# A change to a kernel

A Trainium2 kernel in Tile for eight cores. Each change is traced through the code before it is run; then its result is given, and at the end why.

## The inputs

From the reference program:

~~~python
kernel_name = 'mk_cond_resid_d2_seqx_r2_f8fc12'
~~~

The reference program's inputs, by name, type and shape, before any split over the cores:

~~~text
x: bfloat16 [4, 1024, 512]
cond_2048: bfloat16 [4, 1024]
L0_cond_W_in: bfloat16 [2048, 512]
L0_cond_W_conv: bfloat16 [1024, 1, 4]
L0_cond_b_conv: bfloat16 [1024]
L0_cond_ln_g: bfloat16 [1024]
L0_cond_ln_b: bfloat16 [1024]
L0_cond_W_xproj: bfloat16 [48, 1024]
L0_cond_W_dt: bfloat16 [16, 16]
L0_cond_b_dt: bfloat16 [16]
L0_cond_A_log: bfloat16 [16]
L0_cond_D: bfloat16 [1024]
L0_cond_W_out: bfloat16 [512, 1024]
L1_cond_q_weight: bfloat16 [512, 512]
L1_cond_k_weight: bfloat16 [512, 512]
L1_cond_v_weight: bfloat16 [512, 512]
L1_cond_w_weight: bfloat16 [512, 512]
L1_cond_u_weight: bfloat16 [512, 512]
~~~

## The kernel

This version passes the check below. Parts that the changes do not touch are left out, as marked.

~~~python
from concourse import mybir, bass
from concourse.libnrt import PhysicalAddress
from concourse.kernels.custom_comms.subchip_allgather import plan
from concourse.kernels.custom_comms.operand import DstId, remote_transfer
dt = mybir.dt
A = mybir.AluOpType
AF = mybir.ActivationFunctionType
BF, FH, F32 = dt.bfloat16, dt.float16, dt.float32
NCH = 8
def input_shard_spec():
    ba = ("core_a", "core_b")
    return {
        "x": (ba, None, None),
        "cond_2048": (ba, None),
        "L0_cond_W_conv": ("hbm", None, None),
        "L0_cond_b_conv": ("hbm",),
        "L0_cond_ln_g": ("hbm",),
        "L0_cond_ln_b": ("hbm",),
# ... lines 19 to 25 stand in the diff
        pa = PhysicalAddress.from_phys(w.dst)
        cc.remote_dma_fused([
            remote_transfer(
# ... lines 29 to 35 stand in the diff
def kernel(tc, ins, outs):
    nc = tc.nc
    V, S, G, T, Y = nc.vector, nc.scalar, nc.gpsimd, nc.tensor, nc.sync
    x, cond = ins["x"], ins["cond_2048"]
    W_in = ins["L0_cond_W_in"]
    pid = nc.partition_id()
    par = pid % 2
    sc_dram = nc.dram_tensor("lim_scratch", [NCH, 2, 16, 128], FH)
    gath = [nc.dram_tensor(f"gath{j}", [8 * 128 * 512], BF) for j in range(4)]
    import contextlib
    with contextlib.ExitStack() as st:
        ec = st.enter_context
        cst = ec(tc.sbuf_pool(name="cst", bufs=1))
        natp = ec(tc.sbuf_pool(name="natp", bufs=3))
        wk2 = ec(tc.sbuf_pool(name="wk2", bufs=2))
        wk3 = ec(tc.sbuf_pool(name="wk3", bufs=3))
# ... lines 52 to 62 stand in the diff
        tri = cst.tile([128, 128], BF, name="tri")
        onesb = cst.tile([128, 128], BF, name="onesb")
        G.memset(idf[:], 1.0)
        G.affine_select(out=idf[:], in_=idf[:], compare_op=A.is_equal, fill=0.0, base=0, pattern=[[-1, 128]], channel_multiplier=1)
        V.tensor_copy(idb[:], idf[:])
        G.memset(onesb[:], 1.0)
        G.affine_select(out=tri[:], in_=onesb[:], compare_op=A.is_ge, fill=0.0, base=0, pattern=[[1, 128]], channel_multiplier=-1)
        idh = cst.tile([128, 128], FH, name="idh")
        V.tensor_copy(idh[:], idf[:])
        zer = cst.tile([64, 128], F32, name="zer")
        V.memset(zer[:], 0.0)
        lneg = cst.tile([128, 128], FH, name="lneg")
        lpos = cst.tile([128, 128], FH, name="lpos")
        V.memset(lneg[:], -1.0)
        V.memset(lpos[:], 2.0)
        phalf = cst.tile([128, 32], F32, name="phalf")
# ... lines 79 to 85 stand in the diff
        for q in range(2):
            n = natp.tile([128, 4, 512], BF, tag="nat", name="win_nat")
            Y.dma_start(out=n[:], in_=W_in[bass.ds(q * 1024 + par * 512, 512), :].rearrange("(m p) k -> p m k", p=128))
            win_nat.append(n)
        rows = cst.tile([24, 128], BF, name="rows")
        Y.dma_start(out=rows[0:4, :], in_=cond[0, bass.ds(par * 512, 512)].rearrange("(m p) -> m p", p=128))
        Y.dma_start(out=rows[4:8, :], in_=ins["L0_cond_b_conv"].rearrange("(m p) -> m p", p=128))
        Y.dma_start(out=rows[8:12, :], in_=ins["L0_cond_ln_g"].rearrange("(m p) -> m p", p=128))
        Y.dma_start(out=rows[12:16, :], in_=ins["L0_cond_ln_b"].rearrange("(m p) -> m p", p=128))
        Y.dma_start(out=rows[16:20, :], in_=cond[0, 512:1024].rearrange("(m p) -> m p", p=128))
        Y.dma_start(out=rows[20:24, :], in_=cond[0, 0:512].rearrange("(m p) -> m p", p=128))
        wcv_b = cst.tile([128, 4, 4], BF, name="wcv_b")
        Y.dma_start(out=wcv_b[:], in_=ins["L0_cond_W_conv"].rearrange("(m p) o j -> p m (o j)", p=128))
        wx_nat = cst.tile([48, 512], BF, name="wx_nat")
        Y.dma_start(out=wx_nat[:], in_=ins["L0_cond_W_xproj"][:, :])
        wxd_nat = cst.tile([16, 512], BF, name="wxd_nat")
        Y.dma_start(out=wxd_nat[:], in_=ins["L0_cond_W_xproj"][32:48, :])
        wdt_nat = cst.tile([16, 16], BF, name="wdt_nat")
        Y.dma_start(out=wdt_nat[:], in_=ins["L0_cond_W_dt"][:, :])
        gbb = cst.tile([64, 512], BF, name="gbb")
        V.memset(gbb[:], 0.0)
        D_bc = cst.tile([128, 512], BF, name="D_bc")
        for r in range(2):
            Y.dma_start(out=gbb[32 * r:32 * r + 1, :], in_=ins["L0_cond_ln_g"][:].unsqueeze(0))
            Y.dma_start(out=gbb[32 * r + 1:32 * r + 2, :], in_=ins["L0_cond_ln_b"][:].unsqueeze(0))
        al_bc = cst.tile([128, 16], BF, name="al_bc")
# ... lines 112 to 119 stand in the diff
        ps = mm_ps("cols_ps", BF, 1024)
        T.transpose(ps[:, 0:24], rows[:], idb[0:24, 0:24])
        cols = cst.tile([128, 24], F32, name="cols")
        V.tensor_copy(cols[:], ps[:, 0:24])
        te, bc, gc, bcol, s2c, s1c = (cols[:, 4 * i:4 * i + 4] for i in range(6))
        s1sq = cst.tile([128, 4], BF, name="s1sq")
        V.tensor_tensor(s1sq[:], s1c, s1c, A.mult)
        wcv = cst.tile([128, 4, 4], F32, name="wcv")
        V.tensor_copy(wcv[:], wcv_b[:])
        diag = cst.tile([128, 4, 4, 128], BF, name="diag")
        for m in range(4):
            for j in range(4):
                G.tensor_scalar(diag[:, m, j], idb[:], wcv[:, m, j:j + 1], None, A.mult)
        dg = cst.tile([128, 4, 128], BF, name="dg")
        for m in range(4):
            V.tensor_scalar(dg[:, m], idb[:], gc[:, m:m + 1], None, A.mult)
# ... lines 136 to 140 left out
        for q in range(2):
            for k in range(4):
                ps = mm_ps("wT", BF, 1024)
                for m in range(4):
                    T.transpose(ps[:, m * 128:m * 128 + 128], win_nat[q][:, m, k * 128:k * 128 + 128], idb[:])
                (V.tensor_copy if k % 2 else S.copy)(winT[:, k, q * 512:q * 512 + 512], ps[:, 0:512])
        wdtT_ps = mm_ps("wdtT", BF, 1024)
        T.transpose(wdtT_ps[0:16, 0:16], wdt_nat[:], idb[0:16, 0:16])
# ... lines 149 to 151 left out
        ps = mm_ps("wxT_ps", BF, 1024)
        for m in range(4):
            T.transpose(ps[:, m * 32:m * 32 + 32], wx_nat[0:32, m * 128:m * 128 + 128], idb[0:32, 0:32])
        V.tensor_copy(wxT[:, :, 0:32], ps[:, 0:128].rearrange("p (m j) -> p m j", m=4))
        ps = mm_ps("wxd_ps")
# ... lines 157 to 171 left out
        est0 = wk2.tile([128, 206], F32, tag="est0", name="est0")
        ps = mm_ps("csum")
        for m in range(4):
            T.matmul(ps[:, 0:100], onesb[:], WW[:, m], start=(m == 0), stop=(m == 3))
        V.tensor_copy(est0[:, 106:206], ps[:, 0:100])
        Anc = cst.tile([128, 16], F32, name="Anc")
        cs = cst.tile([128, 100], F32, name="cs")
        xr_prev = [None]
        chunk = [dict() for _ in range(NCH)]
# ... lines 181 to 186 stand in the diff
                for c in range(2):
                    T.transpose(ps[:, k * 256 + c * 128:k * 256 + c * 128 + 128], x_sb[j][:, c, k * 128:k * 128 + 128], idb[:])
            S.copy(xT[:], ps[:].rearrange("p (k t) -> p k t", k=4))
            xr = wk2.tile([128, 4, 259], BF, tag="xr", name="xr")
            if j == 0:
                V.memset(xr[:, :, 0:3], 0.0)
            else:
                G.tensor_copy(xr[:, :, 0:3], xr_prev[0][:, :, 256:259])
            xr_prev[0] = xr
            yield
            for m in range(4):
                ps = mm_ps("xr_ps")
                for k in range(4):
                    T.matmul(ps[:, 0:256], winT[:, k, m * 128:m * 128 + 128], xT[:, k], start=(k == 0), stop=(k == 3))
                S.activation(xr[:, m, 3:259], ps[:, 0:256], AF.Identity, bias=te[:, m:m + 1])
                yield
            xc = wk2.tile([128, 4, 256], BF, tag="xc", name="xc")
            for m in range(4):
                ps = mm_ps("cv_ps")
                for jj in range(4):
                    T.matmul(ps[:, 0:256], diag[:, m, jj], xr[:, m, jj:jj + 256], start=(jj == 0), stop=(jj == 3))
                S.activation(xc[:, m], ps[:, 0:256], AF.Silu, bias=bc[:, m:m + 1])
# ... lines 209 to 211 left out
            S.activation(sq[:], xc[:], AF.Square)
            yield
            es = est0 if j == 0 else wk2.tile([128, 106], F32, tag="est", name="est")
            for c in range(2):
                ps = mm_ps("st_ps")
                for m in range(4):
                    T.matmul(ps[:, 0:51], xc[:, m, c * 128:c * 128 + 128], WW[:, m, 0:51], start=(m == 0), stop=(m == 3))
                for m in range(4):
                    T.matmul(ps[:, 51:53], sq[:, m, c * 128:c * 128 + 128], Wsq[:, m], start=(m == 0), stop=(m == 3))
# ... lines 221 to 227 stand in the diff
                if m == 1:
                    cc.wait_inc(sem_st[j], 8, acquire=[est_r[j][:]])
                ps = mm_ps("g_ps")
                for k in range(4):
                    T.matmul(ps[:, 0:256], winT[:, k, 512 + m * 128:512 + m * 128 + 128], xT[:, k], start=(k == 0), stop=(k == 3))
                S.activation(sg[:, m], ps[:, 0:256], AF.Silu)
                yield
            B["sg"] = sg
        def stage_a2(j):
            B = blk[j]
            er = est_r[j]
            if j == 0:
                G.tensor_tensor(cs[:], er[:, 106:206], B["es"][:, 106:206], A.add)
                G.tensor_tensor(cs[:, 83:99], cs[:, 83:99], bdt_bc[:], A.add)
                S.activation(Anc[:], al_bc[:], AF.Tanh)
                G.tensor_scalar(Anc[:], Anc[:], -0.01, None, A.mult)
            E = V if j == 0 else G
            stt = wk2.tile([128, 2, 53], F32, tag="stt", name="stt")
            E.tensor_tensor(stt[:].rearrange("p c k -> p (c k)"), er[:, 0:106], B["es"][:, 0:106], A.add)
            w = wk2.tile([128, 12, 2], F32, tag="stw", name="stw")
            mu, var, rstd, n2, t1, t2, nm = (w[:, i] for i in range(7))
            pre = wk2.tile([128, 4, 2, 32], F32, tag="pre", name="pre")
            G.memset(pre[:], 1.0)
            E.tensor_scalar(mu, stt[:, :, 48], 1.0 / 1024, None, A.mult)
            E.tensor_tensor(t1, mu, mu, A.mult)
            E.tensor_scalar(var, stt[:, :, 51], 1.0 / 1024, 1e-5, A.mult, A.add)
            E.tensor_tensor(var, var, t1, A.subtract)
            E.tensor_scalar(var, var, 1e-5, None, A.max)
            G.tensor_tensor(rstd, var, nhalf[:, 0:2], A.pow)
# ... lines 257 to 260 left out
            E.tensor_tensor(t2, t2, stt[:, :, 52], A.add)
            E.tensor_tensor(t1, mu, stt[:, :, 49], A.mult)
            E.tensor_scalar(t1, t1, -2.0, None, A.mult)
            E.tensor_tensor(t2, t2, t1, A.add)
# ... lines 265 to 268 left out
            E.tensor_tensor(t2, t2, t1, A.add)
            E.tensor_tensor(t2, t2, rstd, A.mult)
            E.tensor_scalar(t2, t2, cs[:, 99:100], None, A.add)
            E.tensor_scalar(t2, t2, 0.0, 1.0, A.max, A.min)
            G.tensor_tensor(nm, t2, phalf[:, 0:2], A.pow)
            yield
            for c in range(2):
# ... lines 276 to 281 left out
                E.tensor_tensor(p0, p0, cb3, A.add)
# ... lines 283 to 285 left out
            S.activation(pre[:, 2], pre[:, 2], AF.Tanh)
            for c in range(2):
                E.tensor_tensor(pre[:, 2, c, 0:16], pre[:, 2, c, 0:16], Anc[:], A.mult)
            E.tensor_scalar(pre[:, 2], pre[:, 2], 1.0, None, A.add)
            yield
            yield
            ps = mm_ps("prT_ps")
            for i in range(4):
                T.transpose(ps[0:64, i * 128:i * 128 + 128], pre[:, i].rearrange("p c d -> p (c d)"), idf[:])
            rw = wk2.tile([48, 128], FH, tag="rw", name="rw")
            bca = wk2.tile([48, 3, 128], F32, tag="bca", name="bca")
            S.copy(bca[:], ps[0:48, 0:384].rearrange("p (i t) -> p i t", i=3))
            S.copy(rw[:], ps[0:48, 384:512])
            bT, cT, aT = (bca[:, i] for i in range(3))
            yield
            Pp = wk2.tile([48, 128], F32, tag="Pp", name="Pp")
            rP = wk2.tile([48, 128], F32, tag="rP", name="rP")
            V.tensor_tensor_scan(Pp[:], aT, zer[0:48, :], 1.0, A.mult, A.add)
            V.reciprocal(rP[:], Pp[:])
            bdP = wk2.tile([48, 128], F32, tag="bdP", name="bdP")
            V.tensor_tensor(bdP[:], bT, rP[:], A.mult)
            pk = wk2.tile([48, 2, 128], FH, tag="pk", name="pk")
            V.tensor_scalar(pk[:, 0], rP[:], 10.0, None, A.mult)
            V.tensor_tensor(pk[:, 1], cT, Pp[:], A.mult)
            bdb = wk2.tile([48, 128], FH, tag="bdb", name="bdb")
            G.tensor_copy(bdb[:], bdP[:])
            for c in range(2):
                Y.dma_start(out=sc_dram[2 * j + c].rearrange("k d t -> d k t"), in_=pk[32 * c:32 * c + 16])
            pe = wk2.tile([48, 48], F32, tag="pe", name="pe")
            G.tensor_scalar(pe[:], idf[0:48, 0:48], Pp[:, 127:128], None, A.mult)
            yield
            ps2 = mm_ps("bd_ps")
            T.transpose(ps2[:, 0:48], bdP[:], idf[0:48, 0:48])
            T.matmul(ps2[:, 64:112], onesf[0:48, :], pe[:], start=True, stop=True)
            nbd = wk2.tile([128, 48], F32, tag="nbd", name="nbd")
            S.mul(nbd[:], ps2[:, 0:48], -1.0)
            Pe = wk2.tile([128, 48], F32, tag="Pe", name="Pe")
            S.copy(Pe[:], ps2[:, 64:112])
            for c in range(2):
                C = chunk[2 * j + c]
                C["Pe"], C["nbd"] = Pe[:, 32 * c:32 * c + 16], nbd[:, 32 * c:32 * c + 16]
                C["bdb"], C["cP"], C["rw"], C["rstd"] = bdb[32 * c:32 * c + 16], pk[32 * c:32 * c + 16, 1], rw[32 * c:32 * c + 2], rstd[:, c:c + 1]
            yield
        def stage_a3(ci):
            C, c = chunk[ci], ci % 2
            xc = blk[ci // 2]["xc"]
            LR = wk2.tile([128, 512], FH, tag="LR", name="LR")
            for q in range(4):
                Y.dma_start(out=LR[32 * q:32 * q + 1, :], in_=sc_dram[ci, 0:1, 4 * q:4 * q + 4].rearrange("k d t -> k (d t)"))
            C["LR"] = LR
            Tc = wk2.tile([128, 16, 128], FH, tag="Tc", name="Tc")
            for h in range(2):
                E = V if ci == 0 and h else G
                E.tensor_tensor(Tc[:, h * 8:h * 8 + 8], tri[:].unsqueeze(1).to_broadcast([128, 8, 128]), C["nbd"][:, h * 8:h * 8 + 8].unsqueeze(2).to_broadcast([128, 8, 128]), A.mult)
            C["T"] = Tc
            yield
            ps = mm_ps("xn_ps")
            for m in range(4):
                T.matmul(ps[:, m * 128:m * 128 + 128], xc[:, m, c * 128:c * 128 + 128], dg[:, m], start=(m == 0), stop=False, skip_group_check=True)
            T.matmul(ps[:], C["rw"], gb[32 * c:32 * c + 2, :], start=False, stop=True, skip_group_check=True)
            xn = wk3.tile([128, 512], FH, tag="xn", name="xn")
            S.activation(xn[:], ps[:], AF.Copy, scale=C["rstd"])
            C["xn"] = xn
            yield
            ps2 = mm_ps("M_ps")
            T.matmul(ps2[:, 0:128], C["bdb"], C["cP"], start=True, stop=True)
            MT = wk3.tile([128, 128], FH, tag="MT", name="MT")
            S.copy(MT[:], ps2[:, 0:128])
            G.tensor_tensor(MT[:], MT[:], tri[:], A.mult)
            C["MT"] = MT
            xnD = wk3.tile([128, 512], FH, tag="xnD", name="xnD")
            G.tensor_tensor(xnD[:], xn[:], D_bc[:], A.mult)
            C["xnD"] = xnD
            yield
            Cb = wk2.tile([128, 16, 128], FH, tag="Cb", name="Cb")
            Y.dma_start(out=Cb[:], in_=sc_dram[ci, 1].partition_broadcast(128))
            C["Cb"] = Cb
# ... lines 363 to 366 left out
        U = [dict() for _ in range(64)]
        grp = [dict() for _ in range(16)]
        def unit(u):
            return u // 8, (u // 4) % 2, (u // 2) % 2, u % 2
        def scan_prep(u):
            ci, g, hh, dh = unit(u)
            C, R = chunk[ci], grp[u // 4]
            if u % 4 == 0:
                R["lo"] = wk2.tile([128, 2, 16, 128], FH, tag="lo", name="lo")
                R["kk"] = wk2.tile([128, 2, 16, 128], FH, tag="kk", name="kk")
            ht = g * 2 + hh
            ps = psv.tile([128, 1024], F32, tag="pv", name="pv")
# ... lines 379 to 389 stand in the diff
            for q in range(2):
                r = 32 * (dh * 2 + q)
                T.matmul(ps[:, q * 512:q * 512 + 512], lpos[r:r + 1, :], chunk[ci]["LR"][r:r + 1, :], start=False, stop=True, skip_group_check=True, tile_position=(r, 0))
        def scan_e(u):
            ci, g, hh, dh = unit(u)
            e = grp[u // 4]["lo"][:, hh, dh * 8:dh * 8 + 8, 0]
            V.scalar_tensor_tensor(e, qs[g][:, hh, dh * 8:dh * 8 + 8], -10.0, e, A.add, A.max)
        def scan_h0(u):
            ci, g, hh, dh = unit(u)
            e = grp[u // 4]["lo"][:, hh, dh * 8:dh * 8 + 8, 0]
            h0 = U[u]["ps"][:].rearrange("p (d t) -> p d t", d=8)[:, :, 0]
            V.tensor_tensor(h0, e, h0, A.min)
        def scan_run(u):
            ci, g, hh, dh = unit(u)
            R = grp[u // 4]
            V.tensor_tensor_scan(R["kk"][:, hh, dh * 8:dh * 8 + 8].rearrange("p d t -> p (d t)"), R["lo"][:, hh, dh * 8:dh * 8 + 8].rearrange("p d t -> p (d t)"), U[u]["ps"][:], 0.0, A.max, A.min)
        def grp_state(n, hh):
            ci, g = n // 2, n % 2
            R = grp[n]
            G.tensor_tensor(qs[g][:, hh], R["kk"][:, hh, :, 127], R["lo"][:, hh, :, 127], A.subtract)
            G.tensor_tensor(qs[g][:, hh], qs[g][:, hh], chunk[ci]["Pe"], A.mult)
        def grp_ck(n, hh, E):
            kk = grp[n]["kk"]
            E.tensor_tensor(kk[:, hh], kk[:, hh], chunk[n // 2]["Cb"][:], A.mult)
        def grp_sum(n, half):
            ci, g = n // 2, n % 2
            R, C = grp[n], chunk[ci]
            if half == 0:
                R["y"] = mm_ps("yps", F32, 512)
            yo = R["y"][:, 0:256].rearrange("p (h t) -> p h t", h=2)
            if half:
                for hh in range(2):
                    hs = slice((g * 2 + hh) * 128, (g * 2 + hh) * 128 + 128)
                    T.matmul(yo[:, hh], C["xn"][:, hs], C["MT"][:], start=False, stop=False, skip_group_check=True)
                    T.matmul(yo[:, hh], C["xnD"][:, hs], idh[:], start=False, stop=False, skip_group_check=True)
# ... lines 425 to 442 stand in the diff
            for k in range(n):
                ps = mm_ps("wT", BF, 1024)
                for m in range(4):
                    T.transpose(ps[:, m * 128:m * 128 + 128], nat[:, m, k * 128:k * 128 + 128], idb[:])
                (V.tensor_copy if k % 2 and E is V else S.copy)(dst[:, k], ps[:, 0:512])
                yield
        def l1_weights():
            W_out = ins["L0_cond_W_out"]
            for hf in range(2):
                n = natp.tile([128, 4, 512], BF, tag="nat", name="wo_nat")
                Y.dma_start(out=n[:], in_=W_out[:, bass.ds(par * 512 if hf == 0 else 512 - par * 512, 512)].rearrange("(m p) k -> p m k", p=128))
                yield from transpose_w(woT[:, hf * 4:hf * 4 + 4], n, 4, V)
            yield from kqv_weights()
        def kqv_weights():
            for nm in "kvq":
                i = "kquvw".index(nm)
                n = natp.tile([128, 4, 512], BF, tag="nat", name=f"nat_{nm}")
                Y.dma_start(out=n[:], in_=ins[f"L1_cond_{nm}_weight"].rearrange("(m p) k -> p m k", p=128))
                WT[nm] = cst.tile([128, 4, 512], BF, name=f"W{nm}T")[:]
                yield from transpose_w(WT[nm], n, 4, S)
                ws = natp.tile([128, 4, 512], BF, tag="nat", name="ws")
                for h in range(2):
                    S.activation(ws[:, 2 * h:2 * h + 2], WT[nm][:, 2 * h:2 * h + 2], AF.Square)
                    yield
                ps = mm_ps("ss_ps")
# ... lines 468 to 470 left out
                S.copy(ss[:, i], ps[:, 0:4])
# ... lines 472 to 474 left out
        def demod(nm, i):
            G.tensor_scalar(ss[:, i], ss[:, i], 1e-8, None, A.add)
            G.tensor_tensor(dc[:, i], ss[:, i], nhalf[:, 0:4], A.pow)
            if nm == "q":
                G.tensor_tensor(dc[:, i], dc[:, i], dc[:, 0], A.mult)
                G.tensor_scalar(dc[:, i], dc[:, i], 32.0 ** -0.5, None, A.mult)
            if nm == "v":
                G.tensor_tensor(dc[:, i], dc[:, i], s2c, A.mult)
        ss = cst.tile([128, 5, 4], F32, name="ss")
        dc = cst.tile([128, 5, 4], F32, name="dc")
        def late_weights():
            late = cst.tile([128, 2, 4, 512], BF, tag="winT", name="late")
            WT["w"], WT["vu"] = late[:, 0], late[:, 1]
            yield from weights("wuV", G)
        def weights(names, E):
            for nm in names:
                if nm == "V":
                    n = natp.tile([128, 4, 512], BF, tag="nat", name="nat_V")
                    Y.dma_start(out=n[:], in_=ins["L1_cond_v_weight"].rearrange("(m p) k -> p m k", p=128))
                    yield
                    for m in range(4):
                        G.tensor_scalar(n[:, m], n[:, m], dc[:, 3, m:m + 1], None, A.mult)
                    yield
# ... lines 498 to 505 stand in the diff
                n = natp.tile([128, 4, 512], BF, tag="nat", name=f"nat_{nm}")
                Y.dma_start(out=n[:], in_=ins[f"L1_cond_{nm}_weight"].rearrange("(m p) k -> p m k", p=128))
                yield
                ws = natp.tile([128, 4, 512], BF, tag="nat", name="ws")
                si = 1 if nm in "wu" else 0
                for hm in range(2):
                    E.tensor_tensor(ws[:, 2 * hm:2 * hm + 2], n[:, 2 * hm:2 * hm + 2], s_bc[:, si].unsqueeze(1).to_broadcast([128, 2, 512]), A.mult)
                    yield
                for m in range(4):
                    S.activation(ws[:, m], ws[:, m], AF.Square, accum_out=ss[:, i, m:m + 1])
                    yield
                demod(nm, i)
                yield
                for m in range(4):
                    E.tensor_scalar(n[:, m], n[:, m], dc[:, i, m:m + 1], None, A.mult)
                yield
# ... lines 522 to 541 stand in the diff
            bs = wk2.tile([128, 6], F32, tag="bs", name="bs")
            ba = wk2.tile([128, 4], F32, tag="ba", name="ba")
            V.bn_stats(bs[:], x1s[:])
            V.bn_aggr(ba[:, 0:2], bs[:])
            yield
# ... lines 547 to 622 stand in the diff
        run(stage_a(0))
        run(stage_a2(0))
# ... lines 625 to 632 stand in the diff
            jobs.append([16 * (j - 1), 1, stage_a2(j)])
# ... lines 634 to 676 stand in the diff
~~~

## The check

Each version is built for the chip and then run in the instruction-level simulator with its race detector on. The run must end, and the outputs must be finite and agree with the reference within bounds. A version can fail by a data race, a semaphore race, a deadlock, NaN or inf, wrong values, a read of memory that it has not written, or a refusal by the build. The simulator fills memory that was never written with NaN and refuses most reads of bytes that still belong to an earlier tile. Tile gives a tile its slot at its first write; tiles of one tag take their slots in the order in which the code first writes them, while other ready work may be reordered; a deadlock over slots is found when the kernel is built.

## Change 1, to the kernel above

~~~diff
--- before.py
+++ after.py
@@ -19,7 +19,7 @@
         "L0_cond_D": ("hbm",),
         "L0_cond_W_xproj": (None, "hbm"),
     }
-def pair_send(tc, cc, sem, out, in_):
+def pair_send(tc, cc, sem, out, src):
     for arm in tc.SwitchCoreId([mybir.EngineType.Pool], n=128):
         me = plan(2, arm.node_id_4 & 1)[arm.pa.phys]
         (w,) = [w for w in me.writes if w.dst != me.phys]
@@ -29,7 +29,7 @@
                 dst_ids=[DstId(rid=pa.rid, pnc=pa.pnc)],
                 dma_engine_mask=w.engines,
                 remote_sem=sem.sem,
-                src=in_,
+                src=src(me.rank),
                 dst=out,
             )
         ])
@@ -52,11 +52,15 @@
         psv = ec(tc.psum_pool(name="psv", bufs=3))
         psm = ec(tc.psum_pool(name="psm", bufs=2))
         est_r = [cst.tile([128, 206 if j == 0 else 106], F32, name=f"est_r{j}") for j in range(4)]
-        yx = [cst.tile([128, 4, 128], BF, name=f"yx{c}") for c in range(NCH)]
-        shared = [t[:] for t in est_r] + [t[:] for t in yx] + [g[:] for g in gath]
+        yx = [cst.tile([128, 4, 128], BF, name=f"yx{c}") for c in range(4)]
+        kvx = [cst.tile([128, 2, 512], BF, name=f"kvx{c}") for c in range(4)]
+        shared = [t[:] for t in est_r] + [t[:] for t in yx] + [t[:] for t in kvx] + [g[:] for g in gath]
         cc = ec(tc.collective(replica_groups=[list(range(8))], shared_outs=shared, sems=16))
-        sem_st, sem_y, sem_o = cc.sems[0:4], cc.sems[4:12], cc.sems[12:16]
+        sem_st, sem_y, sem_kv, sem_o = (cc.sems[4 * i:4 * i + 4] for i in range(4))
+        mode = {"tail": False}
         def mm_ps(name="mm", dtype=F32, n=512):
+            if mode["tail"]:
+                return psv.tile([128, 2 * n], dtype, tag="pv", name=name)
             return psm.tile([128, n], dtype, tag="mm", name=name)
         idf = cst.tile([128, 128], F32, name="idf")
         idb = cst.tile([128, 128], BF, name="idb")
@@ -79,7 +83,8 @@
         nhalf = cst.tile([128, 32], F32, name="nhalf")
         V.memset(phalf[:], 0.5)
         V.memset(nhalf[:], -0.5)
-        x_sb = [cst.tile([128, 2, 512], BF, name=f"x_sb{j}") for j in range(4)]
+        x_sb = [wk2.tile([128, 2, 512], BF, tag="x_sb", name="x_sb")]
+        xo = [cst.tile([128, 512], BF, name=f"xo{j}") for j in range(4)]
         xv = x[0].rearrange("(j c p) f -> j p c f", p=128, c=2)
         Y.dma_start(out=x_sb[0][:], in_=xv[0])
         win_nat = []
@@ -112,8 +117,8 @@
         bdt_bc = cst.tile([128, 16], BF, name="bdt_bc")
         Y.dma_start(out=al_bc[:], in_=ins["L0_cond_A_log"][:].partition_broadcast(128))
         Y.dma_start(out=bdt_bc[:], in_=ins["L0_cond_b_dt"][:].partition_broadcast(128))
-        for j in range(1, 4):
-            Y.dma_start(out=x_sb[j][:], in_=xv[j])
+        x_sb.append(wk2.tile([128, 2, 512], BF, tag="x_sb", name="x_sb"))
+        Y.dma_start(out=x_sb[1][:], in_=xv[1])
         Y.dma_start(out=D_bc[:], in_=ins["L0_cond_D"][:].partition_broadcast(128))
         s_bc = cst.tile([128, 2, 512], BF, name="s_bc")
         Y.dma_start(out=s_bc[:], in_=cond[0].rearrange("(a k) -> a k", a=2).partition_broadcast(128))
@@ -181,6 +186,10 @@
         blk = [dict() for _ in range(4)]
         def stage_a(j):
             B = blk[j]
+            if j > 1:
+                x_sb.append(wk2.tile([128, 2, 512], BF, tag="x_sb", name="x_sb"))
+                Y.dma_start(out=x_sb[j][:], in_=xv[j])
+                yield
             xT = cst.tile([128, 4, 256], BF, tag="xT", name="xT")
             ps = mm_ps("xT_ps", BF, 1024)
             for k in range(4):
@@ -221,7 +230,7 @@
                 S.copy(es[:, c * 53:c * 53 + 53], ps[:, 0:53])
                 yield
             B["es"] = es
-            pair_send(tc, cc, sem_st[j], est_r[j][:], es[:])
+            pair_send(tc, cc, sem_st[j], est_r[j][:], lambda r: es[:])
             yield
             sg = wk3.tile([128, 4, 256], BF, tag="sg", name="sg")
             for m in range(4):
@@ -379,11 +388,17 @@
             for q in range(2):
                 d0 = dh * 8 + q * 4
                 T.matmul(ps[:, q * 512:q * 512 + 512], C["xn"][:, ht * 128:ht * 128 + 128], C["T"][:, d0:d0 + 4], start=True, stop=False)
+            U[u]["ps"] = ps
+        def scan_lo(u):
+            ci, g, hh, dh = unit(u)
+            C, R, ps = chunk[ci], grp[u // 4], U[u]["ps"]
             for q in range(2):
                 r = 32 * (dh * 2 + q)
                 T.matmul(ps[:, q * 512:q * 512 + 512], lneg[r:r + 1, :], C["LR"][r:r + 1, :], start=False, stop=True, tile_position=(r, 0))
+        def scan_evac(u):
+            ci, g, hh, dh = unit(u)
+            R, ps = grp[u // 4], U[u]["ps"]
             S.copy(R["lo"][:, hh, dh * 8:dh * 8 + 8], ps[:].rearrange("p (d t) -> p d t", d=8))
-            U[u]["ps"] = ps
         def scan_hi(u):
             ci, g, hh, dh = unit(u)
             ps = U[u]["ps"]
@@ -425,18 +440,22 @@
             for d in range(half * 8, half * 8 + 8):
                 T.matmul(yo, idh[:], R["kk"][:, :, d], start=(d == 0), stop=(d == 15), skip_group_check=True)
             if half:
-                if g == 0:
-                    C["yg"] = wk2.tile([128, 4, 128], BF, tag="yg", name="yg")
+                if n % 4 == 0:
+                    pair[n // 4]["yg"] = wk2.tile([128, 2, 4, 128], BF, tag="yg", name="yg")
                 R["ys"] = wk2.tile([128, 2, 128], FH, tag="ys", name="ys")
                 S.copy(R["ys"][:], yo)
         def grp_gate(n):
             ci, g = n // 2, n % 2
             C, tt = chunk[ci], (ci % 2) * 128
-            V.tensor_tensor(C["yg"][:, 2 * g:2 * g + 2], grp[n]["ys"][:], blk[ci // 2]["sg"][:, 2 * g:2 * g + 2, tt:tt + 128], A.mult)
-        def y_send(ci):
-            pair_send(tc, cc, sem_y[ci], yx[ci][:], chunk[ci]["yg"][:])
-        def y_wait(ci):
-            cc.wait_inc(sem_y[ci], 8, acquire=[yx[ci][:]])
+            V.tensor_tensor(pair[n // 4]["yg"][:, ci % 2, 2 * g:2 * g + 2], grp[n]["ys"][:], blk[ci // 2]["sg"][:, 2 * g:2 * g + 2, tt:tt + 128], A.mult)
+        def y_send(j):
+            yg = pair[j]["yg"]
+            pair_send(tc, cc, sem_y[j], yx[j][:], lambda r: yg[:, 1 - r])
+            yo = wk2.tile([128, 4, 128], BF, tag="yo", name="yo")
+            G.tensor_copy(yo[:], yg[:, bass.ds(par, 1)].rearrange("p o m t -> p (o m) t"))
+            pair[j]["yo"] = yo
+        def y_wait(j):
+            cc.wait_inc(sem_y[j], 8, acquire=[yx[j][:]])
         woT = cst.tile([128, 8, 512], BF, name="woT")
         WT = {}
         def transpose_w(dst, nat, n, E):
@@ -498,8 +517,8 @@
                     for ik in range(4):
                         ps = mm_ps("wvu")
                         for om in range(4):
-                            T.matmul(ps[:], n[:, om, ik * 128:ik * 128 + 128], WT["u"][:, om], start=(om == 0), stop=(om == 3))
-                        S.copy(WT["vu"][:, ik], ps[:])
+                            T.matmul(ps[:, 0:512], n[:, om, ik * 128:ik * 128 + 128], WT["u"][:, om], start=(om == 0), stop=(om == 3))
+                        S.copy(WT["vu"][:, ik], ps[:, 0:512])
                         yield
                     continue
                 i = "kquvw".index(nm)
@@ -522,20 +541,19 @@
                 if nm not in WT:
                     WT[nm] = (natp.tile([128, 4, 512], BF, tag="nat", name="WuT") if nm == "u" else cst.tile([128, 4, 512], BF, name=f"W{nm}T"))[:]
                 yield from transpose_w(WT[nm], n, 4, E)
-        KT = cst.tile([128, 4, 1024], BF, name="KT")
-        VV = cst.tile([128, 8, 512], BF, name="VV")
+        pair = [dict() for _ in range(4)]
+        kvs = [cst.tile([128, 2, 512], BF, name=f"kvs{j}") for j in range(4)]
         QT = cst.tile([128, 4, 512], BF, name="QT")
         xq = cst.tile([128, 4, 4, 128], BF, name="xq")
-        pair = [dict() for _ in range(4)]
-        def stage_c(ci):
-            j, c = ci // 2, ci % 2
-            C = chunk[ci]
-            xs = x_sb[j][:, c]
-            ps = mm_ps("op")
-            T.matmul(ps[:], idb[:], xs, start=True, stop=False)
+        def stage_c(j):
+            xs = xo[j][:]
+            Y.dma_start(out=xs, in_=x[0, bass.ds(j * 256 + par * 128, 128), :])
+            yield
+            ps = mm_ps("op")[:, 0:512]
+            T.matmul(ps, idb[:], xs, start=True, stop=False)
             for k in range(8):
-                T.matmul(ps[:], (C["yg"] if k < 4 else yx[ci])[:, k % 4], woT[:, k], start=False, stop=(k == 7))
-            S.copy(xs, ps[:])
+                T.matmul(ps, (pair[j]["yo"] if k < 4 else yx[j])[:, k % 4], woT[:, k], start=False, stop=(k == 7))
+            S.copy(xs, ps)
             yield
             x1s = wk2.tile([128, 512], BF, tag="x1s", name="x1s")
             V.tensor_tensor(x1s[:], xs, s_bc[:, 0], A.mult)
@@ -547,76 +565,124 @@
             G.tensor_scalar(ba[:, 2:3], ba[:, 1:2], 1e-5, None, A.add)
             G.tensor_tensor(ba[:, 2:3], ba[:, 2:3], nhalf[:, 0:1], A.pow)
             yield
-            yield
             V.tensor_scalar(x1s[:], x1s[:], ba[:, 0:1], ba[:, 2:3], A.subtract, A.mult)
             yield
-            if c == 0:
-                pair[j]["xhT"] = wk2.tile([128, 4, 2, 128], BF, tag="xhT", name="xhT")
-            xhT = pair[j]["xhT"]
             ps = mm_ps("xh_ps", BF, 1024)
             for k in range(4):
                 T.transpose(ps[:, k * 128:k * 128 + 128], x1s[:, k * 128:k * 128 + 128], idb[:])
-            S.copy(xhT[:, :, c], ps[:, 0:512].rearrange("p (k t) -> p k t", k=4))
-            yield
-            ps = mm_ps("k_ps")
+            S.copy(xq[:, j], ps[:, 0:512].rearrange("p (k t) -> p k t", k=4))
+            yield
+            ps = mm_ps("k_ps")[:, 0:512]
             for o in range(4):
                 for k in range(4):
-                    T.matmul(ps[:, o * 128:o * 128 + 128], WT["k"][:, k, o * 128:o * 128 + 128], xhT[:, k, c], start=(k == 0), stop=(k == 3))
-            S.copy(KT[:, :, ci * 128:ci * 128 + 128], ps[:].rearrange("p (o t) -> p o t", o=4))
-            yield
-            ps = mm_ps("v_ps")
+                    T.matmul(ps[:, o * 128:o * 128 + 128], WT["k"][:, k, o * 128:o * 128 + 128], xq[:, j, k], start=(k == 0), stop=(k == 3))
+            S.copy(kvs[j][:, 0], ps)
+            yield
+            ps = mm_ps("v_ps")[:, 0:512]
             for k in range(4):
-                T.matmul(ps[:], xhT[:, k, c], WT["v"][:, k], start=(k == 0), stop=(k == 3))
-            S.copy(VV[:, ci], ps[:])
-            yield
-            if c == 1:
-                G.tensor_copy(xq[:, j], xhT[:, :, bass.ds(par, 1), :].rearrange("p k o t -> p k (o t)"))
-                yield
-                ps = mm_ps("q_ps")
-                for o in range(4):
-                    for k in range(4):
-                        T.matmul(ps[:, o * 128:o * 128 + 128], WT["q"][:, k, o * 128:o * 128 + 128], xq[:, j, k], start=(k == 0), stop=(k == 3))
-                for o in range(4):
-                    S.mul(QT[:, o, j * 128:j * 128 + 128], ps[:, o * 128:o * 128 + 128], dc[:, 1, o:o + 1])
-                yield
-        def stage_d():
-            at = natp.tile([128, 4, 512], BF, tag="nat", name="at")
+                T.matmul(ps, xq[:, j, k], WT["v"][:, k], start=(k == 0), stop=(k == 3))
+            S.copy(kvs[j][:, 1], ps)
+            yield
+            pair_send(tc, cc, sem_kv[j], kvx[j][:], lambda r: kvs[j][:])
+            ps = mm_ps("q_ps")[:, 0:512]
+            for o in range(4):
+                for k in range(4):
+                    T.matmul(ps[:, o * 128:o * 128 + 128], WT["q"][:, k, o * 128:o * 128 + 128], xq[:, j, k], start=(k == 0), stop=(k == 3))
+            for o in range(4):
+                S.mul(QT[:, o, j * 128:j * 128 + 128], ps[:, o * 128:o * 128 + 128], dc[:, 1, o:o + 1])
+            yield
+            cc.wait_inc(sem_kv[j], 8, acquire=[kvx[j][:]])
+            yield
+        at = [None]
+        acc = [dict() for _ in range(4)]
+        tiles = [t for j in range(4) for t in (kvs[j], kvx[j])]
+        def ex_tile(i):
+            return wk2.tile([128, 1024], BF, tag="kk" if i % 2 else "lo", name="ex")
+        def unit_rows(g, hp, kt, nq, first, last):
+            st_ = {}
+            def sc():
+                st_["ps"] = ps = psv.tile([128, 1024], F32, tag="pv", name="sc")
+                for hh in range(2):
+                    h = hp * 2 + hh
+                    T.matmul(ps[:, hh * 512:hh * 512 + nq], tiles[kt][32 * h:32 * h + 32, 0, g * 128:g * 128 + 128], QT[32 * h:32 * h + 32, g, 0:nq], start=True, stop=True, tile_position=(32 * h, 0))
+            def ex():
+                st_["ex"] = e = ex_tile(hp)
+                S.activation(e[:].rearrange("p (h q) -> p h q", h=2)[:, :, 0:nq], st_["ps"][:].rearrange("p (h q) -> p h q", h=2)[:, :, 0:nq], AF.Exp)
+            def av():
+                if first:
+                    acc[g]["po"], acc[g]["pd"] = psm.tile([128, 512], F32, tag="mm", name="po"), psm.tile([128, 512], F32, tag="mm", name="pd")
+                for hh in range(2):
+                    h = hp * 2 + hh
+                    e = st_["ex"][:, hh * 512:hh * 512 + nq]
+                    s0, s1 = kt == kt0[0], kt == kt0[1]
+                    T.matmul(acc[g]["po"][32 * h:32 * h + 32, 0:nq], tiles[kt][:, 1, g * 128 + 32 * h:g * 128 + 32 * h + 32], e, start=s0, stop=s1, tile_position=(0, 32 * h))
+                    T.matmul(acc[g]["pd"][32 * h:32 * h + 32, 0:nq], onesb[:, 0:32], e, start=s0, stop=s1, tile_position=(0, 32 * h))
+            kt0 = (first_kt[0], first_kt[1])
+            return sc, ex, av
+        first_kt = [0, 5]
+        def unit_last(g, hp, kq, first):
+            st_ = {}
+            def sc():
+                st_["ps"] = ps = psv.tile([128, 1024], F32, tag="pv", name="sc")
+                for k in range(4):
+                    for hh in range(2):
+                        h = hp * 2 + hh
+                        T.matmul(ps[:, hh * 512 + k * 128:hh * 512 + k * 128 + 128], tiles[kq * 4 + k][32 * h:32 * h + 32, 0, g * 128:g * 128 + 128], QT[32 * h:32 * h + 32, g, 384:512], start=True, stop=True, tile_position=(32 * h, 0))
+            def ex():
+                st_["ex"] = e = ex_tile(hp)
+                S.activation(e[:], st_["ps"][:], AF.Exp)
+            def av():
+                if first:
+                    acc[g]["po"], acc[g]["pd"] = psm.tile([128, 512], F32, tag="mm", name="po"), psm.tile([128, 512], F32, tag="mm", name="pd")
+                for k in range(4):
+                    kt = kq * 4 + k
+                    for hh in range(2):
+                        h = hp * 2 + hh
+                        e = st_["ex"][:, hh * 512 + k * 128:hh * 512 + k * 128 + 128]
+                        T.matmul(acc[g]["po"][32 * h:32 * h + 32, 0:128], tiles[kt][:, 1, g * 128 + 32 * h:g * 128 + 32 * h + 32], e, start=(kt == 0), stop=(kt == 7), tile_position=(0, 32 * h))
+                        T.matmul(acc[g]["pd"][32 * h:32 * h + 32, 0:128], onesb[:, 0:32], e, start=(kt == 0), stop=(kt == 7), tile_position=(0, 32 * h))
+            return sc, ex, av
+        def keep(g):
+            acc[g]["s"] = t = wk2.tile([128, 2, 384], F32, tag="Cb" if g % 2 else "Tc", name="acc")
+            V.tensor_copy(t[:, 0], acc[g]["po"][:, 0:384])
+            V.tensor_copy(t[:, 1], acc[g]["pd"][:, 0:384])
+        def norm_rows(g):
+            t = acc[g]["s"]
+            V.tensor_tensor(t[:, 0], t[:, 0], acc[g]["po"][:, 0:384], A.add)
+            V.tensor_tensor(t[:, 1], t[:, 1], acc[g]["pd"][:, 0:384], A.add)
+            V.reciprocal(t[:, 1], t[:, 1])
+            V.scalar_tensor_tensor(at[0][:, g, 0:384], t[:, 0], dc[:, 3, g:g + 1], t[:, 1], A.mult, A.mult)
+        def norm_last(g):
+            t = acc[g]["s"]
+            V.reciprocal(t[:, 1, 0:128], acc[g]["pd"][:, 0:128])
+            V.scalar_tensor_tensor(at[0][:, g, 384:512], acc[g]["po"][:, 0:128], dc[:, 3, g:g + 1], t[:, 1, 0:128], A.mult, A.mult)
+        def run_units(units, between=lambda i: None):
+            n = len(units)
+            for i in range(-2, n):
+                if i + 2 < n:
+                    units[i + 2][0]()
+                if i >= 0:
+                    units[i][1]()
+                    units[i][2]()
+                    if units[i][3]:
+                        units[i][3]()
+                    between(i)
+        gath_src = [nc.dram_tensor(f"gsrc{j}", [128 * 512], BF) for j in range(4)]
+        ov = outs[0][:, :, :].rearrange("b (j p t) f -> j b p t f", j=4, p=2)
+        def final(j):
+            ps = mm_ps("fin")[:, 0:512]
             for g in range(4):
-                po = mm_ps("po")
-                pd = mm_ps("pd")
-                for kt in range(8):
-                    for hp in range(2):
-                        ps = psv.tile([128, 1024], F32, tag="pv", name="sc")
-                        for hh in range(2):
-                            h = hp * 2 + hh
-                            T.matmul(ps[:, hh * 512:hh * 512 + 512], KT[32 * h:32 * h + 32, g, kt * 128:kt * 128 + 128], QT[32 * h:32 * h + 32, g], start=True, stop=True, tile_position=(32 * h, 0))
-                        ex = wk2.tile([128, 1024], BF, tag="kk" if hp else "lo", name="ex")
-                        S.activation(ex[:], ps[:], AF.Exp)
-                        for hh in range(2):
-                            h = hp * 2 + hh
-                            e = ex[:, hh * 512:hh * 512 + 512]
-                            T.matmul(po[32 * h:32 * h + 32, :], VV[:, kt, g * 128 + 32 * h:g * 128 + 32 * h + 32], e, start=(kt == 0), stop=(kt == 7), tile_position=(0, 32 * h))
-                            T.matmul(pd[32 * h:32 * h + 32, :], onesb[:, 0:32], e, start=(kt == 0), stop=(kt == 7), tile_position=(0, 32 * h))
-                rd = wk2.tile([128, 512], F32, tag="Tc", name="rd")
-                V.reciprocal(rd[:], pd[:])
-                V.scalar_tensor_tensor(at[:, g], po[:], dc[:, 3, g:g + 1], rd[:], A.mult, A.mult)
-            ov = outs[0][:, :, :].rearrange("b (j p t) f -> j b p t f", j=4, p=2)
-            for j in range(4):
-                ps = mm_ps("fin")
-                for g in range(4):
-                    T.matmul(ps[:], at[:, g, j * 128:j * 128 + 128], WT["w"][:, g], start=(g == 0), stop=False)
-                for k in range(4):
-                    T.matmul(ps[:], xq[:, j, k], WT["vu"][:, k], start=False, stop=(k == 3))
-                ob = wk2.tile([128, 512], BF, tag="ob", name="ob")
-                V.tensor_tensor(ob[:], ps[:], x_sb[j][:, bass.ds(par, 1), :].rearrange("p o f -> p (o f)"), A.add)
-                obd = gath_src[j]
-                Y.dma_start(out=obd[:].rearrange("(p f) -> p f", p=128), in_=ob[:])
-                cc.remote_dma_broadcast_einops(gath[j][:], obd[:], remote_sem=sem_o[j], repeat="R c -> S (R c)")
-                cc.wait_inc(sem_o[j], gath_inc, acquire=[gath[j][:]])
-                for b in range(4):
-                    Y.dma_start(out=ov[j, b], in_=gath[j][b * 131072:(b + 1) * 131072].rearrange("(p t f) -> p t f", p=2, t=128))
-        gath_inc = 16
-        gath_src = [nc.dram_tensor(f"gsrc{j}", [128 * 512], BF) for j in range(4)]
+                T.matmul(ps, at[0][:, g, j * 128:j * 128 + 128], WT["w"][:, g], start=(g == 0), stop=False)
+            for k in range(4):
+                T.matmul(ps, xq[:, j, k], WT["vu"][:, k], start=False, stop=(k == 3))
+            ob = wk2.tile([128, 512], BF, tag="ob", name="ob")
+            V.tensor_tensor(ob[:], ps, xo[j][:], A.add)
+            obd = gath_src[j]
+            Y.dma_start(out=obd[:].rearrange("(p f) -> p f", p=128), in_=ob[:])
+            cc.remote_dma_broadcast_einops(gath[j][:], obd[:], remote_sem=sem_o[j], repeat="R c -> S (R c)")
+            cc.wait_inc(sem_o[j], 16, acquire=[gath[j][:]])
+            for b in range(4):
+                Y.dma_start(out=ov[j, b], in_=gath[j][b * 131072:(b + 1) * 131072].rearrange("(p t f) -> p t f", p=2, t=128))
         def run(gen):
             for _ in gen:
                 pass
@@ -625,8 +691,8 @@
         run(stage_a3(0))
         run(stage_a(1))
         jobs = []
-        for ci in range(NCH):
-            jobs.append([8 * ci + 15, 1, stage_c(ci)])
+        for j in range(4):
+            jobs.append([16 * j + 22, 1, stage_c(j)])
         for j in range(1, 4):
             if j > 1:
                 jobs.append([16 * (j - 2), 1, stage_a(j)])
@@ -634,43 +700,76 @@
         for ci in range(1, NCH):
             jobs.append([8 * (ci - 1) + 1 if ci % 2 else 8 * (ci - 1) + 2, 1, stage_a3(ci)])
         jobs.append([0, 2, l1_weights()])
-        jobs.append([42, 1, late_weights()])
+        jobs.append([36, 1, late_weights()])
         EN = mybir.EngineType
+        def slot(s):
+            if s + 2 < 64:
+                scan_prep(s + 2)
+                scan_lo(s + 2)
+            if 0 <= s + 1 < 64:
+                scan_hi(s + 1)
+            if s + 2 < 64:
+                scan_evac(s + 2)
+            if 0 <= s + 1 < 64:
+                scan_e(s + 1)
+            if 0 <= s < 64:
+                scan_run(s)
+            if 0 <= s + 1 < 64:
+                scan_h0(s + 1)
+            for n in range(16):
+                sl = 4 * n + 3
+                if s == sl - 1:
+                    grp_state(n, 0)
+                    grp_ck(n, 0, G)
+                if s == sl + 1:
+                    grp_state(n, 1)
+                if s == sl + 2:
+                    grp_ck(n, 1, V)
+                if s == sl + 3:
+                    grp_sum(n, 0)
+                if s == sl + 4:
+                    grp_sum(n, 1)
+                if s == sl + 5:
+                    grp_gate(n)
+                if n % 4 == 3 and s == sl + 6:
+                    y_send(n // 4)
+                if n % 4 == 3 and s == sl + 7:
+                    y_wait(n // 4)
+            for job in jobs:
+                if s >= job[0] and job[2] is not None:
+                    for _ in range(job[1]):
+                        if next(job[2], 1) == 1:
+                            job[2] = None
+                            break
         with tc.manual_schedule(engines={EN.PE, EN.Activation, EN.DVE, EN.Pool}):
-            for s in range(-2, 96):
-                if 0 <= s + 1 < 64:
-                    scan_hi(s + 1)
-                if s + 2 < 64:
-                    scan_prep(s + 2)
-                if 0 <= s + 1 < 64:
-                    scan_e(s + 1)
-                if 0 <= s < 64:
-                    scan_run(s)
-                if 0 <= s + 1 < 64:
-                    scan_h0(s + 1)
-                for n in range(16):
-                    sl = 4 * n + 3
-                    if s == sl - 1:
-                        grp_state(n, 0)
-                        grp_ck(n, 0, G)
-                    if s == sl + 1:
-                        grp_state(n, 1)
-                    if s == sl + 2:
-                        grp_ck(n, 1, V)
-                    if s == sl + 3:
-                        grp_sum(n, 0)
-                    if s == sl + 4:
-                        grp_sum(n, 1)
-                    if s == sl + 5:
-                        grp_gate(n)
-                    if n % 2 and s == sl + 6:
-                        y_send(n // 2)
-                    if n % 2 and s == sl + 7:
-                        y_wait(n // 2)
-                for job in jobs:
-                    if s >= job[0] and job[2] is not None:
-                        for _ in range(job[1]):
-                            if next(job[2], 1) == 1:
-                                job[2] = None
-                                break
-        stage_d()
+            for s in range(-2, 64):
+                slot(s)
+            mode["tail"] = True
+            units = []
+            for g in range(4):
+                for kt in range(6):
+                    for hp in range(2):
+                        end = kt == 5 and hp == 1
+                        units.append((*unit_rows(g, hp, kt, 384, kt == 0 and hp == 0, end), (lambda g=g: keep(g)) if end else None))
+            tail = [63]
+            def between(i):
+                tail[0] += 1
+                slot(tail[0])
+            run_units(units, between)
+            at[0] = natp.tile([128, 4, 512], BF, tag="nat", name="at")
+            first_kt[0], first_kt[1] = 6, 7
+            units = []
+            for g in range(4):
+                for kt in (6, 7):
+                    for hp in range(2):
+                        end = kt == 7 and hp == 1
+                        units.append((*unit_rows(g, hp, kt, 384, kt == 6 and hp == 0, end), (lambda g=g: norm_rows(g)) if end else None))
+            run_units(units)
+            units = []
+            for g in range(4):
+                for kq in range(2):
+                    for hp in range(2):
+                        end = kq == 1 and hp == 1
+                        units.append((*unit_last(g, hp, kq, kq == 0 and hp == 0), (lambda g=g: norm_last(g)) if end else None))
+            run_units(units, lambda i: final(i // 4) if i in (3, 7, 11) else None)
+            final(3)
~~~

### Trace

1. Hunks in order.
- `pair_send` takes a function of `me.rank`.
- `yx` shrinks to 4; `kvx` is new; the 16 semaphores are regrouped; `mm_ps` switches to `psv` tag "pv" when `mode["tail"]` is set.
- `x_sb` becomes a wk2 tag of 2 and `xo` is new; block loads move into `stage_a`.
- `scan_prep` splits into prep, `scan_lo` and `scan_evac`.
- `yg` covers two chunks; `yo` is new.
- `wvu` reads `ps[:, 0:512]`.
- `stage_c` works per pair, on own rows only, and exchanges `kvs` into `kvx`.
- Attention becomes `unit_rows`, `unit_last`, `keep`, `norm_*` and `run_units`; `final` is per j.
- Job starts: `stage_c` at `16 * j + 22`, `late_weights` at 36 (was 42).
- Slots from 64 on run inside `between`, among attention units.

2. Semaphores. `cc.sems[4 * i:4 * i + 4]` for i 0 to 3 gives four groups out of `sems=16`. Each of `sem_y[j]` and `sem_kv[j]` has one `pair_send` and one wait for 8, the amount used for `sem_st`. `yx[j]` and `kvx[j]` are separate tiles per j and none is rewritten. These close.

3. Peer rows. `yg[:, 1 - r]` goes out and `yg[:, bass.ds(par, 1)]` stays. `xo[j]` holds rows `j * 256 + par * 128`, which are chunk `2j + par`. The same chunk is kept, so the halves match if rank equals par; the win_nat slices by `par` and the rank in `plan(2, ...)` fit that reading, though `plan` is not printed.

4. Is x written before `stage_a` reads it? `x_sb[0]` and `x_sb[1]` are loaded early; for j = 2 the append makes index 2 and the DMA precedes the transposes. The tag has 2 slots; block 2 takes block 0's after its transposes. Old residual readers of `x_sb` are gone and use `xo`. Closed.

5. SBUF: `yx` saves 4 KiB; `x_sb` plus `xo` is 4 + 4 KiB against 8; `kvs` plus `kvx` is 16 KiB against KT plus VV at 16; `yg` adds 2, `yo` adds 2, `xhT` frees 4. No growth.

6. First trips of the unit loop. `kt0 = (first_kt[0], first_kt[1])` runs when the unit is made, so the first list keeps (0, 5) and the second (6, 7). Start flags are per 32-row quadrant of `po` and `pd`, matching the PSUM rule in the Trainium skill (PSUM) that clearing is per bank and quadrant. In `sc`, hh 0 and 1 write different 2 KiB banks, so the two row tiles do not share one.

7. Are tiles 0 to 5 ready at slot 64? `stage_c(2)` starts at 54: DMA 54, op 55, stats 56, pow 57, normalise 58, transpose 59, k 60, v 61, send and q 62, wait 63. `QT[:, :, 0:384]` and `kvx[2]` are complete in program order before unit 0. `stage_c(3)` starts at 70, behind `y_wait(3)` at 70, and ends at 79; the first list has 48 units, slots 64 to 111. Closed.

8. Slots of "pv" in the tail. `psv` has `bufs=3`, and each tail tile is `[128, 2 * n]`: 4 KiB, one slot. Units need it too. With `run_units`:
- i = -2 writes sc(0); i = -1 writes sc(1).
- i = 0: sc(2), ex(0), av(0), slot 64. Live after ex(0): sc(1), sc(2), one free.
- i = 1: sc(3), ex(1), av(1), slot 65. Live: sc(2), sc(3), one free.
- i = 2: sc(4), ex(2), av(2), slot 66. Live: sc(3), sc(4), one free.
So each tail slot can hold one extra tile at a time until the next `ex`.

9. Which slots take one that persists? `grp_sum(15, 0)` runs where `s == sl + 3` with sl = 63, that is 66, and `R["y"] = mm_ps("yps", F32, 512)` now goes to "pv". It is read only by `S.copy(R["ys"][:], yo)` in `grp_sum(15, 1)` at 67. After it in slot 66 the three slots are sc(3), sc(4) and y.

10. Does any job ask for another in slot 66? Count `late_weights`, one step per slot from 36. For "w": DMA 1, hm 2, Square 4, demod 1, scale 1, transposes 4, so 13 steps, slots 36 to 48. For "u" likewise 49 to 61. For "V": DMA 62, scale 63, then `for ik in range(4)` with `mm_ps("wvu")` at 64, 65, 66 and 67. In slot 66 the job loop follows the `grp_sum` line, so `wvu` for ik = 2 is the fourth "pv" tile.

11. Can one of the three be freed without it?
- sc(3) is freed by ex(3), an `S.activation` at i = 3, written after `S.copy(WT["vu"][:, ik], ps[:, 0:512])` of slot 66 on the same ScalarE.
- sc(4) is freed by ex(4), later still.
- y is freed by the copy in slot 67, after PE matmuls that follow the `wvu` matmuls on PE.
The wvu matmul waits for a slot; its S.copy waits for the matmul; ex(3) stands behind that copy. The block is under `tc.manual_schedule` with PE and Activation in its engine set, whose name and hand-ordered slots point to each engine keeping the written order. The Trainium skill (PSUM) states that the ScalarE queue is strict FIFO, and matmuls start in program order. That is a cycle.

12. Could ik = 2 be elsewhere? `stage_c(2)` is finished and `stage_c(3)` is later, and each job has its own one-step budget, so nothing shifts the count. Slots 64 and 65 hold one extra tile each and drain. In slot 67, sc(5) waits for ex(3), then y is copied out before `wvu` ik = 3, which would be fine alone. Before the change, `yps` and `wvu` drew on `psm` with two slots and did not compete with score tiles.

13. Other places. `acc` tiles [128, 2, 384] F32 are 3 KiB in 4 KiB tags Tc and Cb, two slots each, held for four g. `ex` in lo and kk follows groups 14 and 15; ex(3) can take ex(1)'s kk slot after av(1). `final` uses one transient "pv" tile. `at` takes a nat slot after late_weights ends. These close.

14. Weighing: one fault stands, four tiles wanted in three "pv" slots at slot 66, with every release behind the waiter on PE or ScalarE. It depends on no data or timing, only on the engines keeping the written order. The forecast is a deadlock found when the slots are assigned.

Verdict before the run: it deadlocks (chance of passing: 12 in 100).

### Result

The version deadlocked.

~~~text
concourse.bass_interp.DeadlockException: Deadlock detected!
Tile wvu_4348 (needed by I-4349, InstMatmult from kernel.py::520) is waiting for a slot of tag 'pv' of pool 'psv' (bufs=3); all of that tag's slots are held by sc_4314, sc_4330, yps_4339.
If the tiles on a line above must be live at the same time, raise bufs= for their tag or give some of them another tag.
Core 0, ins I-4350, InstMatmult from kernel.py::520 deadlocked waiting for instruction I-4349, InstMatmult from kernel.py::520 to start in instruction I-4350
Core 0, ins I-4351, InstMatmult from kernel.py::520 deadlocked waiting for instruction I-4350, InstMatmult from kernel.py::520 to start in instruction I-4351
Core 0, ins I-4353, InstTensorCopy from kernel.py::521 deadlocked waiting for instruction I-4352, InstMatmult from kernel.py::520 to complete in instruction I-4353
Core 0, ins I-4355, InstMatmult from kernel.py::607 deadlocked waiting for instruction I-4349, InstMatmult from kernel.py::520 to start in instruction I-4355
Core 0, ins I-4355, InstMatmult from kernel.py::607 deadlocked waiting for instruction I-4352, InstMatmult from kernel.py::520 to start in instruction I-4355
Core 0, ins I-4356, InstMatmult from kernel.py::607 deadlocked waiting for instruction I-4355, InstMatmult from kernel.py::607 to start in instruction I-4356
Core 0, ins I-4358, InstActivation from kernel.py::610 deadlocked waiting for instruction I-4353, InstTensorCopy from kernel.py::521 to start in instruction I-4358
Core 0, ins I-4359, InstMatmult from kernel.py::618 deadlocked waiting for instruction I-4358, InstActivation from /
~~~

## Trying a fix

Steps 9 to 11 of the trace found this fault: `wvu_4348` waits for tag 'pv' (`bufs=3`), held by `sc_4314`, `sc_4330` and `yps_4339`. A repair must keep `wvu` off slot 66; `psm` cannot take it, since `po` and `pd` fill both its slots.

~~~diff
--- before.py
+++ after.py
@@ -701,5 +701,5 @@
             jobs.append([8 * (ci - 1) + 1 if ci % 2 else 8 * (ci - 1) + 2, 1, stage_a3(ci)])
         jobs.append([0, 2, l1_weights()])
-        jobs.append([36, 1, late_weights()])
+        jobs.append([32, 1, late_weights()])
         EN = mybir.EngineType
         def slot(s):
~~~

Started at 32, the same 28 steps put the four `wvu` tiles in slots 60 to 63, before `mode["tail"]` is set, so they use `psm`. Slot 66 then holds sc(3), sc(4) and `yps`, three tiles for three slots. The new risk is `late` taking the buffer of `winT`: its first write falls in slot 41, and `stage_a(3)`, started at 16, should be done near slot 34. A later fault in the new attention code, hidden until now, is the larger doubt. Chance of passing: 77 in 100.

The patched version passed the check.

The pass confirms that the build gets past slot 66 and the results agree, though the patched version was not run on a chip. The patch cures the fault: all four `wvu` tiles now come from `psm`. It gives up the later start of `late_weights`. "A repair must keep `wvu` off slot 66" is too strong: issuing ex(3) before `wvu` would also free a slot. That `stage_a(3)` ends near slot 34 leaned on left-out lines 209 to 211.

## Why change 1 failed

The rule comes from the printed code and the check: live tiles of tag "pv" must fit `bufs=3`, and when all its slots are held, at least one holder must have a release that does not stand, on an engine that keeps the written order, behind the work that waits for a slot. Before the change `yps` and `wvu` drew on the two-slot `psm`, while `stage_d` made its score tiles only after the slots had ended.

On a chip. The build stops while the instructions are being ordered, so no program exists and nothing reaches a chip.

The trace in hindsight. Steps 8 to 11 decided it, and their counts hold: `grp_sum(15, 0)` falls at 66 and `wvu` at 64 to 67.

Step 12, "each job has its own one-step budget", is false: `jobs.append([0, 2, l1_weights()])` gives two. That job ends long before the tail, so the count stands. Step 7, which calls `kvx[2]` "complete in program order before unit 0", is false for that tile: `cc.wait_inc` only declares the count, and the later reads of the buffer named by `acquire=` wait for it.

Step 11 inferred the kept engine order from `manual_schedule`; the chain of instructions in the message bears it out. Step 3 rested on the unprinted `plan`; the patched version keeps that mapping and its values agree with the reference.

To carry over. When a change moves helper PSUM tiles into the tag of a software-pipelined loop under a manual schedule, count in each interleaved slot the look-ahead tiles plus every helper tile against `bufs`. Where the count exceeds `bufs`, check that enough of the earlier tiles have a release that does not stand, directly or through other engines, behind the waiting tile's instructions.
